# A change to a kernel

A Trainium2 kernel in Tile for eight cores. Each change is traced through the code before it is run; then its result is given, and at the end why.

## The inputs

From the reference program:

~~~python
kernel_name = 'mk_prb_d1_jaxref_r4_0970cb'
_drawn_inputs = setup_float32
def setup_float32(seed: int=0):
    np.random.seed(seed)
    _w = jnp.asarray
    def _L0_attn_setup():
        import jax, jax.numpy as jnp
        import numpy as np
        B, L, D = (2, 512, 256)
        H, HD = (16, 64)
        LD = 64
        key = jax.random.key(0)
        ks = jax.random.split(key, 6)
        s = lambda fan_in: 1.0 / np.sqrt(fan_in)
        x_bld = jax.random.normal(ks[0], (B, L, D), dtype=jnp.float32)
        Wq = jax.random.normal(ks[1], (D, H, HD), dtype=jnp.float32) * s(D)
        Wkv_down = jax.random.normal(ks[2], (D, LD), dtype=jnp.float32) * s(D)
        Wk_up = jax.random.normal(ks[3], (LD, H, HD), dtype=jnp.float32) * s(LD)
        Wv_up = jax.random.normal(ks[4], (LD, H, HD), dtype=jnp.float32) * s(LD)
        Wout = jax.random.normal(ks[5], (H, HD, D), dtype=jnp.float32) * s(H * HD)
        return {'x_bld': x_bld, 'Wq': Wq, 'Wkv_down': Wkv_down, 'Wk_up': Wk_up, 'Wv_up': Wv_up, 'Wout': Wout}
    _L0_attn_in = _L0_attn_setup()
    def _L0_ffn_setup():
        import jax, jax.numpy as jnp
        import numpy as np
        D_MODEL = 256
        key = jax.random.key(0)
        k_x, k_w, k_a1, k_a2 = jax.random.split(key, 4)
        x = jax.random.normal(k_x, (4, 512, D_MODEL), dtype=jnp.float32)
        weight = jax.random.normal(k_w, (D_MODEL, D_MODEL), dtype=jnp.float32) * 0.02
        aux_weight1 = jax.random.normal(k_a1, (D_MODEL, D_MODEL), dtype=jnp.float32) * 0.02
        aux_weight2 = jax.random.normal(k_a2, (D_MODEL, D_MODEL), dtype=jnp.float32) * 0.02
        bias = jnp.zeros((D_MODEL,), dtype=jnp.float32)
        return {'x': x, 'weight': weight, 'aux_weight1': aux_weight1, 'aux_weight2': aux_weight2, 'bias': bias}
    _L0_ffn_in = _L0_ffn_setup()
    _d = {'L0_attn_x_bld': _L0_attn_in['x_bld'], 'L0_attn_Wq': _L0_attn_in['Wq'], 'L0_attn_Wkv_down': _L0_attn_in['Wkv_down'], 'L0_attn_Wk_up': _L0_attn_in['Wk_up'], 'L0_attn_Wv_up': _L0_attn_in['Wv_up'], 'L0_attn_Wout': _L0_attn_in['Wout'], 'L0_ffn_weight': _L0_ffn_in['weight'], 'L0_ffn_aux_weight1': _L0_ffn_in['aux_weight1'], 'L0_ffn_aux_weight2': _L0_ffn_in['aux_weight2'], 'L0_ffn_bias': _L0_ffn_in['bias']}
    _x0 = _d['L0_attn_x_bld']
    _d['L0_attn_x_bld'] = jax.random.normal(jax.random.fold_in(jax.random.key(0), 1), (8, 1024, 256), dtype=_x0.dtype)
    del _x0
    return _d
def setup_float32(seed=0):
    import zlib
    import numpy as np
    out = dict(_drawn_inputs(seed))
    spreads = {'L0_ffn_bias': (0.0, 0.1)}
    factors = {}
    for name, (base, spread) in spreads.items():
        noise = np.random.default_rng([zlib.crc32(name.encode()), seed]).standard_normal(out[name].shape)
        drawn = base * np.exp(spread * noise) if base else spread * noise
        out[name] = jnp.asarray(drawn.astype(out[name].dtype))
    for name, factor in factors.items():
        out[name] = (out[name] * factor).astype(out[name].dtype)
    return out
def setup_inputs():
    return {k: jnp.asarray(v).astype(jnp.bfloat16) for k, v in setup_float32(0).items()}
~~~

## The kernel

This version passes the check below.

~~~python
import concourse.tile as tile
from concourse import bass, mybir
from concourse.libnrt import PhysicalAddress
from concourse.replica_groups import get_dma_mask_from_physical, logical_to_physical_core_id
BF = mybir.dt.bfloat16
F32 = mybir.dt.float32
ACT = mybir.ActivationFunctionType
ALU = mybir.AluOpType
ET = mybir.EngineType
NC = 4
ORDER = (3, 2, 1, 0)
LAST = ORDER[-1]
def input_shard_spec():
    return {"L0_attn_x_bld": (("core_a", "core_b", "hbm"), None, None)}
def kernel(tc, ins, outs):
    nc = tc.nc
    x = ins["L0_attn_x_bld"]
    out = outs[0]
    with (
        tc.sbuf_pool(name="const", bufs=1) as cp,
        tc.sbuf_pool(name="work", bufs=2) as wp,
        tc.sbuf_pool(name="pp", bufs=8) as pp,
        tc.psum_pool(name="ps", bufs=1) as sps,
        tc.psum_pool(name="po", bufs=1) as ops,
        tc.psum_pool(name="pm", bufs=1) as mps,
    ):
        msgs = [[2 * c, 2 * c + 1] for c in ORDER[:-1]] + [[2 * LAST], [2 * LAST + 1]]
        recv = [cp.tile([128, 8, len(m), 256], BF, name=f"recv{i}") for i, m in enumerate(msgs)]
        with tc.collective(replica_groups=[list(range(8))], shared_outs=[r[:] for r in recv], sems=NC + 1) as cc:
            with tc.manual_schedule(engines={ET.PE, ET.Activation, ET.DVE, ET.Pool}):
                body(tc, nc, cc, ins, x, out, recv, cp, wp, pp, sps, ops, mps)
def body(tc, nc, cc, ins, x, out, recv, cp, wp, pp, sps, ops, mps):
    warm = cp.tile([128, 512], BF, name="warm")
    nc.vector.memset(warm[:], 0.0)
    x_sb = cp.tile([128, 8, 256], BF, name="x_sb")
    xr = x[0].rearrange("(t p) d -> p t d", p=128)
    kw_sb = cp.tile([64, 1024], BF, name="kw_sb")
    wv_sb = cp.tile([64, 1024], BF, name="wv_sb")
    wq_sb = cp.tile([128, 2, 1024], BF, name="wq_sb")
    wqr = ins["L0_attn_Wq"].rearrange("(c p) h k -> p c (h k)", p=128)
    wd_sb = cp.tile([128, 2, 2, 64], BF, name="wd_sb")
    wdr = ins["L0_attn_Wkv_down"].rearrange("(c p) l -> p c l", p=128)
    wo_sb = cp.tile([128, 8, 256], BF, name="wo_sb")
    w1_sb = cp.tile([128, 2, 256], BF, name="w1_sb")
    w2_sb = cp.tile([128, 2, 256], BF, name="w2_sb")
    w3_sb = cp.tile([128, 2, 256], BF, name="w3_sb")
    bias_sb = cp.tile([128, 256], BF, name="bias_sb")
    ident = cp.tile([128, 128], BF, name="ident")
    def ld_x(i, eng):
        eng.dma_start(out=x_sb[:, 2 * i:2 * i + 2, :], in_=xr[:, 2 * i:2 * i + 2, :])
    ld_x(3, nc.sync)
    nc.scalar.dma_start(out=kw_sb[:], in_=ins["L0_attn_Wk_up"].rearrange("c h k -> c (h k)"))
    ld_x(0, nc.sync)
    nc.scalar.dma_start(out=wq_sb[:, :, 0:512], in_=wqr[:, :, 0:512])
    ld_x(1, nc.sync)
    nc.scalar.dma_start(out=wd_sb[:, :, 0, :], in_=wdr)
    ld_x(2, nc.sync)
    nc.sync.dma_start(out=wq_sb[:, :, 512:1024], in_=wqr[:, :, 512:1024])
    nc.sync.dma_start(out=wv_sb[:], in_=ins["L0_attn_Wv_up"].rearrange("c h k -> c (h k)"))
    nc.sync.dma_start(out=wo_sb[:], in_=ins["L0_attn_Wout"].rearrange("(j s) k o -> (s k) j o", s=2))
    nc.sync.dma_start(out=w1_sb[:], in_=ins["L0_ffn_weight"].rearrange("(c p) o -> p c o", p=128))
    nc.sync.dma_start(out=w2_sb[:], in_=ins["L0_ffn_aux_weight1"].rearrange("(c p) o -> p c o", p=128))
    nc.sync.dma_start(out=w3_sb[:], in_=ins["L0_ffn_aux_weight2"].rearrange("(c p) o -> p c o", p=128))
    nc.sync.dma_start(out=bias_sb[:], in_=ins["L0_ffn_bias"][None, :].to_broadcast([128, 256]))
    nhalf = cp.tile([128, 2], F32, name="nhalf")
    nc.gpsimd.memset(nhalf[:], -0.5)
    nc.gpsimd.memset(ident[:], 1.0)
    nc.gpsimd.affine_select(out=ident[:], in_=ident[:], pattern=[[-1, 128]], compare_op=ALU.is_equal,
                            fill=0.0, base=0, channel_multiplier=1)
    wkbd = cp.tile([128, 8, 128], BF, name="wkbd")
    wvbd = cp.tile([128, 8, 128], BF, name="wvbd")
    nc.vector.memset(wkbd[:], 0.0)
    nc.vector.memset(wvbd[:], 0.0)
    lat_aug = cp.tile([128, 8, 65], BF, name="lat_aug")
    nc.vector.memset(lat_aug[:, :, 64:65], 1.0)
    flip = [0]
    def stage(shape, dt):
        flip[0] += 1
        n = ("m", "s0", "o", "s1", "s2")[flip[0] % 5]
        return {"m": mps, "o": ops}.get(n, sps).tile(shape, dt, name=n)
    def stage2(shape, dt):
        flip[0] += 1
        return (mps, sps)[flip[0] % 2].tile(shape, dt, name=("m", "s2")[flip[0] % 2])
    def stage_m(shape, dt):
        return ops.tile(shape, dt, name="o")
    def misc(shape, dt):
        return mps.tile(shape, dt, name="m")
    st = cp.tile([128, 8, 6], F32, name="st")
    mv = cp.tile([128, 8, 2], F32, name="mv")
    rstd = cp.tile([128, 8, 1], F32, name="rstd")
    xn = cp.tile([128, 8, 256], BF, name="xn")
    xnT = cp.tile([128, 2, 1024], BF, name="xnT")
    def ln_stats(i):
        for t in (2 * i, 2 * i + 1):
            nc.vector.bn_stats(out=st[:, t, :], in_=x_sb[:, t, :])
            nc.vector.bn_aggr(out=mv[:, t, :], in_=st[:, t, :])
        t2 = slice(2 * i, 2 * i + 2)
        nc.gpsimd.tensor_scalar_add(rstd[:, t2, :], mv[:, t2, 1:2], 1e-5)
        nc.gpsimd.tensor_tensor(out=rstd[:, t2, :], in0=rstd[:, t2, :], in1=nhalf[:, :, None], op=ALU.pow)
    def ln_norm(i, eng):
        for t in (2 * i, 2 * i + 1):
            eng.tensor_scalar(out=xn[:, t, :], in0=x_sb[:, t, :], scalar1=mv[:, t, 0:1],
                              scalar2=rstd[:, t, :], op0=ALU.subtract, op1=ALU.mult)
    def evac(eng, out_, in_):
        if eng == "A":
            nc.scalar.copy(out=out_, in_=in_)
        else:
            nc.vector.tensor_copy(out=out_, in_=in_)
    def xn_t(i, alloc, eng):
        pt = alloc([128, 2, 2, 128], BF)
        for c in range(2):
            for k in range(2):
                nc.tensor.transpose(pt[:, c, k, :], xn[:, 2 * i + k, c * 128:(c + 1) * 128], ident[:])
        evac(eng, xnT[:, :, i * 256:(i + 1) * 256], pt[:].rearrange("p c k q -> p c (k q)"))
    wqT = cp.tile([128, 8, 2, 128], BF, name="wqT")
    wqk = cp.tile([128, 2, 8, 128], BF, name="wqk")
    wvo = cp.tile([128, 8, 256], BF, name="wvo")
    w12T = cp.tile([128, 2, 256], BF, name="w12T")
    w1T = cp.tile([128, 2, 256], BF, name="w1T")
    wf = cp.tile([128, 2, 256], BF, name="wf")
    xf = cp.tile([128, 8, 256], F32, name="xf")
    def kv_t(dst, src, alloc, engs):
        pt = alloc([128, 8, 64], BF)
        for j in range(8):
            nc.tensor.transpose(pt[:, j, :], src[:, j * 128:(j + 1) * 128], ident[0:64, 0:64])
        for a in range(2):
            for s in range(2):
                h = slice(s * 64, s * 64 + 64)
                evac(engs[a], dst[h, 4 * a:4 * a + 4, h], pt[h, 4 * a:4 * a + 4, :])
    def wq_t(jj, alloc, eng):
        pt = alloc([128, 2, 2, 128], BF)
        for k in range(2):
            for c in range(2):
                nc.tensor.transpose(pt[:, k, c, :], wq_sb[:, c, (2 * jj + k) * 128:(2 * jj + k + 1) * 128], ident[:])
        evac(eng, wqT[:, 2 * jj:2 * jj + 2].rearrange("p a b c -> p (a b c)"), pt[:].rearrange("p a b c -> p (a b c)"))
    def wqk_mm(half, c, alloc, eng):
        pw = alloc([128, 4, 128], F32)
        for i in range(4):
            j = 4 * half + i
            nc.tensor.matmul(pw[:, i, :], lhsT=wqT[:, j, c, :], rhs=wkbd[:, j, :], start=True, stop=True)
        evac(eng, wqk[:, c, 4 * half:4 * half + 4, :], pw[:])
    latT = cp.tile([128, 1024], BF, name="latT")
    def lat(i, alloc, engs):
        pl = alloc([128, 384], F32)
        q = slice(i * 256, i * 256 + 256)
        for c in range(2):
            nc.tensor.matmul(pl[:, 0:256], lhsT=wd_sb[:, c, :, :].rearrange("p a l -> p (a l)"),
                             rhs=xnT[:, c, q], start=(c == 0), stop=(c == 1))
        for k in range(2):
            t = 2 * i + k
            for c in range(2):
                nc.tensor.matmul(pl[:, 256 + 64 * k:320 + 64 * k], lhsT=xnT[:, c, t * 128:(t + 1) * 128],
                                 rhs=wd_sb[:, c, 0, :], start=(c == 0), stop=(c == 1))
        evac(engs[0], latT[:, q], pl[:, 0:256])
        evac(engs[1], lat_aug[:, 2 * i:2 * i + 2, 0:64], pl[:, 256:384].rearrange("p (a b) -> p a b", a=2))
    def wvo_mm(i, eng="D"):
        pw = misc([128, 2, 256], F32)
        for k in range(2):
            nc.tensor.matmul(pw[:, k, :], lhsT=wvbd[:, 2 * i + k, :], rhs=wo_sb[:, 2 * i + k, :], start=True, stop=True)
        evac(eng, wvo[:, 2 * i:2 * i + 2], pw[:])
    def w1_t():
        pt = misc([128, 2, 2, 128], BF)
        for c in range(2):
            for k in range(2):
                nc.tensor.transpose(pt[:, k, c, :], w1_sb[:, c, k * 128:(k + 1) * 128], ident[:])
        nc.vector.tensor_copy(out=w1T[:].rearrange("p a b -> p (a b)"), in_=pt[:].rearrange("p a b c -> p (a b c)"))
    def wf_mm(dst, lh, rh):
        pw = misc([128, 2, 256], F32)
        for m in range(2):
            for c in range(2):
                nc.tensor.matmul(pw[:, m, :], lhsT=lh[:, c, m * 128:(m + 1) * 128], rhs=rh[:, c, :],
                                 start=(c == 0), stop=(c == 1))
        nc.vector.tensor_copy(out=dst[:], in_=pw[:])
    hbs = {}
    def ffn_a(i):
        pf = misc([128, 2, 256], F32)
        for k in range(2):
            for c in range(2):
                t = 2 * i + k
                nc.tensor.matmul(pf[:, k, :], lhsT=xnT[:, c, t * 128:(t + 1) * 128], rhs=wf[:, c, :],
                                 start=(c == 0), stop=(c == 1))
        hbs[i] = wp.tile([128, 2, 256], F32, name="hb")
        nc.vector.tensor_add(hbs[i][:], pf[:], bias_sb[:, None, :].to_broadcast([128, 2, 256]))
    def ffn_b(i):
        nc.scalar.activation(out=hbs[i][:], in_=hbs[i][:], func=ACT.Tanh)
        nc.gpsimd.tensor_add(xf[:, 2 * i:2 * i + 2, :], hbs[i][:], x_sb[:, 2 * i:2 * i + 2, :])
    qT = cp.tile([128, NC, 8, 256], BF, name="qT")
    def qproj2(c, j, eng="D", alloc=misc):
        pq = alloc([128, 2, 256], F32)
        for i in range(2):
            for k in range(2):
                nc.tensor.matmul(pq[:, i, :], lhsT=wqk[:, k, j + i, :], rhs=xnT[:, k, c * 256:(c + 1) * 256],
                                 start=(k == 0), stop=(k == 1))
        evac(eng, qT[:, c, j:j + 2, :], pq[:])
    def qproj(c, j, pq):
        for k in range(2):
            nc.tensor.matmul(pq, lhsT=wqk[:, k, j, :], rhs=xnT[:, k, c * 256:(c + 1) * 256],
                             start=(k == 0), stop=(k == 1))
        return lambda: nc.vector.tensor_copy(out=qT[:, c, j, :], in_=pq)
    rall = cp.tile([128, NC, 8, 2, 2], F32, name="rall")
    outt = cp.tile([128, NC, 2, 256], BF, name="outt")
    ons = {c: cp.tile([128, 2, 8, 128], BF, name=f"on{c}") for c in range(NC)}
    oTs = {c: cp.tile([128, 8, 256], BF, name=f"oT{c}") for c in range(NC)}
    def y_half(c, qb):
        py = misc([128, 256], F32)
        for j in range(8):
            nc.tensor.matmul(py[:], lhsT=oTs[c][:, j, qb * 128:(qb + 1) * 128], rhs=wvo[:, j, :],
                             start=(j == 0), stop=(j == 7))
        nc.vector.tensor_add(outt[:, c, qb], py[:], xf[:, 2 * c + qb, :])
    def send(ci, c, tt):
        lo, hi = tt[0] - 2 * c, tt[-1] - 2 * c + 1
        for arm in tc.SwitchCoreId([ET.Pool, ET.SP], n=128):
            me = arm.logical % 8
            base = arm.logical - me
            dst = logical_to_physical_core_id(base, arm.node_id_4)
            dpa = PhysicalAddress.from_phys(dst, node_id=arm.node_id_4)
            if me == 0:
                orr = out.rearrange("b (t p) d -> p b t d", p=128)
                nc.sync.dma_start(out=orr[:, 0, tt[0]:tt[-1] + 1, :], in_=outt[:, c, lo:hi])
            else:
                mask = get_dma_mask_from_physical(arm.pa.phys, dst)
                cc.remote_dma(recv[ci][:, me], outt[:, c, lo:hi], remote_sem=cc.sems[ci],
                              pid=dpa.pnc, routing_id=dpa.rid, dma_engine_mask=mask)
    def receive(ci, tt, engs):
        for arm in tc.SwitchCoreId([ET.Pool, ET.SP, ET.Activation], n=128):
            me = arm.logical % 8
            base = arm.logical - me
            dst = logical_to_physical_core_id(base, arm.node_id_4)
            if me == 0:
                cc.wait_entry_barrier(synchronizes=[recv[ci][:]])
                inc = 0
                for r in range(1, 8):
                    p = logical_to_physical_core_id(base + r, arm.node_id_4)
                    inc += bin(get_dma_mask_from_physical(p, dst)).count("1")
                cc.wait_inc(cc.sems[ci], inc, acquire=[recv[ci][:]])
                orr = out.rearrange("b (t p) d -> p b t d", p=128)
                for i, t in enumerate(tt):
                    engs[i].dma_start(out=orr[:, 1:8, t, :], in_=recv[ci][:, 1:8, i, :])
    sflip = [0]
    def s_part(c, j, g):
        sflip[0] += 1
        n = sflip[0] % (2 if c == LAST else 3)
        sp = sps.tile([128, 2, 512], F32, name=f"s{n}")
        pt = pp.tile([128, 2, 512], BF, name="pt")
        if g < c:
            blocks = [(2 * g, 0, 0), (2 * g + 1, 256, 0)]
            w = 512
        else:
            blocks = [(2 * c, 0, 0), (2 * c + 1, 256, 128)]
            w = 384
        for kb, col, q0 in blocks:
            for s in range(2):
                h = slice(s * 64, s * 64 + 64)
                nc.tensor.matmul(sp[:, s, col:col + 256 - q0], lhsT=latT[h, kb * 128:(kb + 1) * 128],
                                 rhs=qT[h, c, j, q0:256], start=True, stop=True)
        nc.scalar.activation(out=pt[:, :, 0:w], in_=sp[:, :, 0:w], func=ACT.Exp, scale=0.125)
        if g == c:
            v = pt[:].rearrange("p s (b q) -> p s b q", b=2)[:, :, :, 0:128]
            nc.gpsimd.affine_select(out=v, in_=v, pattern=[[0, 2], [0, 2], [1, 128]], compare_op=ALU.is_ge,
                                    fill=0.0, base=0, channel_multiplier=-1)
        return pt, blocks
    pos = {}
    seen = {}
    def pv_part(c, j, pt, blocks):
        first = (c, j) not in pos
        if first:
            pos[c, j] = (misc if c == LAST and j % 2 else stage_m)([128, 2, 2, 65], F32)
            seen[c, j] = 0
        po = pos[c, j]
        for kb, col, q0 in blocks:
            for qb in range(q0 // 128, 2):
                for s in range(2):
                    o = col + qb * 128 - q0
                    nc.tensor.matmul(po[:, qb, s, :], lhsT=pt[:, s, o:o + 128], rhs=lat_aug[:, kb, :],
                                     start=first, stop=True, skip_group_check=True)
                    first = False
        seen[c, j] += 1
        if seen[c, j] == c + 1:
            nc.vector.reciprocal(out=rall[:, c, j], in_=po[:, :, :, 64])
            nc.vector.tensor_mul(ons[c][:, :, j, :].rearrange("p b (s k) -> p b s k", s=2), po[:, :, :, 0:64],
                                 rall[:, c, j][:, :, :, None].to_broadcast([128, 2, 2, 64]))
            return True
        return False
    def tr(items, extra=()):
        pt = misc([128, 2, 2, 256], BF)
        for i, (c, j) in enumerate(items):
            for qb in range(2):
                nc.tensor.transpose(pt[:, 0, i, qb * 128:(qb + 1) * 128], ons[c][:, qb, j, :], ident[:])
        ev = [f(pt[:, 1].bitcast(F32).rearrange("p a b -> p (a b)")) for f in extra]
        for i, (c, j) in enumerate(items):
            nc.vector.tensor_copy(out=oTs[c][:, j, :], in_=pt[:, 0, i, :])
        for e in ev:
            e()
    ws = sps.tile([128, 2, 512], F32, name="s2")
    for _ in range(6):
        nc.tensor.matmul(ws[:, 0, :], lhsT=warm[:, 0:128], rhs=warm[:], start=True, stop=True)
    def dummy(n):
        pd = mps.tile([128, 256], F32, name="m")
        for _ in range(n):
            nc.tensor.matmul(pd[:], lhsT=warm[:, 0:128], rhs=warm[:, 0:256], start=True, stop=True)
    ln_stats(3)
    kv_t(wkbd, kw_sb, stage, "AA")
    wq_t(0, stage, "A")
    wq_t(1, stage, "A")
    ln_stats(0)
    nc.gpsimd.tensor_copy(out=wd_sb[:, :, 1, :], in_=wd_sb[:, :, 0, :])
    ln_norm(3, nc.vector)
    xn_t(3, stage, "A")
    ln_stats(1)
    wqk_mm(0, 0, stage, "A")
    wqk_mm(0, 1, stage, "A")
    ln_norm(0, nc.vector)
    xn_t(0, stage, "A")
    ln_stats(2)
    lat(3, stage, "DD")
    qproj2(3, 0, "A", stage)
    ln_norm(1, nc.vector)
    lat(0, stage, "DD")
    xn_t(1, stage, "A")
    ln_norm(2, nc.vector)
    G = []
    for c in ORDER:
        for j in range(8):
            G += [(c, j, g) for g in [c] + list(range(c))]
    B = [G[i:i + 2] for i in range(0, len(G), 2)]
    nb = len(B)
    start = {c: min(b for b in range(nb) if any(g[0] == c for g in B[b])) for c in ORDER}
    fill = {}
    def L(f, *a):
        return lambda *b: f(*a, *b)
    PRE, MID, POST = 0, 1, 2
    ext = {}
    def put(b, pos, f):
        fill.setdefault((b, pos), []).append(f)
    def place(slots, fs):
        n = len(slots)
        for i, f in enumerate(fs):
            put(*slots[(i * n) // len(fs)], f)
    c1, c2, c3 = (start[c] for c in ORDER[1:])
    put(0, POST, L(lat, 1, misc, "DD"))
    put(0, POST, L(xn_t, 2, stage_m, "D"))
    put(0, POST, L(lat, 2, misc, "DD"))
    put(0, POST, L(wq_t, 2, stage_m, "D"))
    put(1, PRE, L(wq_t, 3, misc, "D"))
    put(1, PRE, L(qproj2, 3, 2, "D", stage_m))
    put(1, POST, L(wqk_mm, 1, 0, misc, "D"))
    put(2, PRE, L(wqk_mm, 1, 1, misc, "D"))
    put(3, POST, L(qproj2, 3, 4))
    put(4, PRE, L(qproj2, 3, 6))
    for k in range(NC - 1):
        for j in range(8):
            ext[ORDER[k], j] = L(qproj, ORDER[k + 1], j)
    place([(b, PRE) for b in range(6, c1 + 1, 2)][:6],
          [L(kv_t, wvbd, wv_sb, misc, "DD"), L(w1_t), L(wvo_mm, 0), L(wf_mm, w12T, w2_sb, w1T), L(wvo_mm, 1),
           L(wf_mm, wf, w12T, w3_sb)])
    sl = [(c1, PRE)]
    for b in range(c1, c2, 3):
        sl += [(b + 1, POST), (b + 2, MID)]
    place(sl, [L(wvo_mm, 2), L(wvo_mm, 3), L(ffn_a, 3), L(ffn_a, 2), L(y_half, 3, 0), L(y_half, 3, 1),
               L(ffn_a, 1), L(ffn_a, 0)])
    for i, d in ((3, 4), (2, 6), (1, 11), (0, 13)):
        put(c1 + d, POST, L(ffn_b, i))
    put(c2 + 2, POST, L(y_half, 2, 0))
    put(c2 + 4, POST, L(y_half, 2, 1))
    put(c3 + 2, MID, L(y_half, 1, 0))
    put(c3 + 3, MID, L(y_half, 1, 1))
    for k, b in ((0, c2), (1, c2 + 7), (2, c3 + 4)):
        c = ORDER[k]
        put(b, POST, L(send, k, c, (2 * c, 2 * c + 1)))
    for k, b in ((0, c2 + 3), (1, c3 + 3), (2, c3 + 5)):
        c = ORDER[k]
        put(b, POST, L(receive, k, (2 * c, 2 * c + 1), (nc.sync, nc.sync)))
    ylast = {}
    def tail_tile():
        if 0 not in ylast:
            ylast[0] = sps.tile([128, 2, 512], F32, name="s2")
        return ylast[0]
    def y_last(j):
        py = tail_tile()[:, 0, :].rearrange("p (b d) -> p b d", b=2)
        for qb in range(2):
            nc.tensor.matmul(py[:, qb, :], lhsT=oTs[LAST][:, j, qb * 128:(qb + 1) * 128], rhs=wvo[:, j, :],
                             start=(j == 0 and qb == 0), stop=(j == 7), skip_group_check=True)
    tsl = [0]
    def tr_last(items):
        pt = tail_tile()[:, 1, :].bitcast(BF)
        for (c, j) in items:
            o = 256 * (tsl[0] % 4)
            tsl[0] += 1
            for qb in range(2):
                nc.tensor.transpose(pt[:, o + qb * 128:o + (qb + 1) * 128], ons[c][:, qb, j, :], ident[:])
            nc.vector.tensor_copy(out=oTs[c][:, j, :], in_=pt[:, o:o + 256])
    pend = {}
    done, older, ys = [], [], []
    b = 0
    while b < nb or pend or done or older or ys:
        if b < nb:
            pend[b] = [(g, s_part(*g)) for g in B[b]]
        pv = sorted(pend.pop(b - 1, []), key=lambda z: (z[0][1], z[0][2] == z[0][0]))
        if b > nb:
            older, done = older + done, []
        last = older and older[0][0] == LAST
        if older and not last:
            tr(older, [ext[d] for d in older if d in ext])
        for j in ys:
            y_last(j)
        ys = []
        for f in fill.pop((b, PRE), []):
            f()
        new = []
        for i in range(2):
            if i < len(pv):
                (g, (pt, blocks)) = pv[i]
                if pv_part(g[0], g[1], pt, blocks):
                    new.append(g[:2])
            if i == 0:
                if last:
                    tr_last(older)
                    ys = [j for (c, j) in older]
                for f in fill.pop((b, MID), []):
                    f()
        done, older = new, done
        for f in fill.pop((b, POST), []):
            f()
        b += 1
    assert not fill, fill
    c = LAST
    for qb in range(2):
        nc.vector.tensor_add(outt[:, c, qb], tail_tile()[:, 0, 256 * qb:256 * qb + 256], xf[:, 2 * c + qb, :])
        send(NC - 1 + qb, c, (2 * c + qb,))
    receive(NC - 1, (2 * c,), (nc.sync,))
    receive(NC, (2 * c + 1,), (nc.scalar,))
~~~

## The check

Each version is built for the chip and then run in the instruction-level simulator with its race detector on. The run must end, and the outputs must be finite and agree with the reference within bounds. A version can fail by a data race, a semaphore race, a deadlock, NaN or inf, wrong values, a read of memory that it has not written, or a refusal by the build. The simulator fills memory that was never written with NaN and refuses most reads of bytes that still belong to an earlier tile. Tile gives a tile its slot at its first write; tiles of one tag take their slots in the order in which the code first writes them, while other ready work may be reordered; a deadlock over slots is found when the kernel is built. The race detector takes semaphore waits and drains, with what follows from them, as order. Queue order serves between TensorE's matmuls and transposes, except in the row-tile case below; on another engine it does not order a compute instruction's write after an earlier compute instruction's read, whatever the distance. It also counts as data races, when nothing orders them, two engines on one PSUM bank and 32-partition quadrant, reads included; two matmuls from different row tiles of one tiling mode into one bank and quadrant; and two Pool instructions in which different Q7 cores both read or both write the same 16 partitions, the cores being counted from each operand's start partition. A wait on an engine's compute instruction covers its earlier compute instructions. Most reads of SBUF or PSUM bytes last written under another tensor's name are refused, padding included.

## Change 1, to the kernel above

~~~diff
--- before.py
+++ after.py
@@ -19,7 +19,7 @@
     with (
         tc.sbuf_pool(name="const", bufs=1) as cp,
         tc.sbuf_pool(name="work", bufs=2) as wp,
-        tc.sbuf_pool(name="pp", bufs=8) as pp,
+        tc.sbuf_pool(name="pp", bufs=10) as pp,
         tc.psum_pool(name="ps", bufs=1) as sps,
         tc.psum_pool(name="po", bufs=1) as ops,
         tc.psum_pool(name="pm", bufs=1) as mps,
@@ -78,13 +78,9 @@
         flip[0] += 1
         n = ("m", "s0", "o", "s1", "s2")[flip[0] % 5]
         return {"m": mps, "o": ops}.get(n, sps).tile(shape, dt, name=n)
-    def stage2(shape, dt):
-        flip[0] += 1
-        return (mps, sps)[flip[0] % 2].tile(shape, dt, name=("m", "s2")[flip[0] % 2])
-    def stage_m(shape, dt):
-        return ops.tile(shape, dt, name="o")
+    bank = ["m"]
     def misc(shape, dt):
-        return mps.tile(shape, dt, name="m")
+        return {"m": mps, "o": ops}[bank[0]].tile(shape, dt, name=bank[0])
     st = cp.tile([128, 8, 6], F32, name="st")
     mv = cp.tile([128, 8, 2], F32, name="mv")
     rstd = cp.tile([128, 8, 1], F32, name="rstd")
@@ -179,24 +175,19 @@
                 t = 2 * i + k
                 nc.tensor.matmul(pf[:, k, :], lhsT=xnT[:, c, t * 128:(t + 1) * 128], rhs=wf[:, c, :],
                                  start=(c == 0), stop=(c == 1))
-        hbs[i] = wp.tile([128, 2, 256], F32, name="hb")
+        hbs[i] = cp.tile([128, 2, 256], F32, name=f"hb{i}")
         nc.vector.tensor_add(hbs[i][:], pf[:], bias_sb[:, None, :].to_broadcast([128, 2, 256]))
     def ffn_b(i):
         nc.scalar.activation(out=hbs[i][:], in_=hbs[i][:], func=ACT.Tanh)
         nc.gpsimd.tensor_add(xf[:, 2 * i:2 * i + 2, :], hbs[i][:], x_sb[:, 2 * i:2 * i + 2, :])
     qT = cp.tile([128, NC, 8, 256], BF, name="qT")
-    def qproj2(c, j, eng="D", alloc=misc):
+    def qproj(c, j, eng="D", alloc=misc):
         pq = alloc([128, 2, 256], F32)
         for i in range(2):
             for k in range(2):
                 nc.tensor.matmul(pq[:, i, :], lhsT=wqk[:, k, j + i, :], rhs=xnT[:, k, c * 256:(c + 1) * 256],
                                  start=(k == 0), stop=(k == 1))
         evac(eng, qT[:, c, j:j + 2, :], pq[:])
-    def qproj(c, j, pq):
-        for k in range(2):
-            nc.tensor.matmul(pq, lhsT=wqk[:, k, j, :], rhs=xnT[:, k, c * 256:(c + 1) * 256],
-                             start=(k == 0), stop=(k == 1))
-        return lambda: nc.vector.tensor_copy(out=qT[:, c, j, :], in_=pq)
     rall = cp.tile([128, NC, 8, 2, 2], F32, name="rall")
     outt = cp.tile([128, NC, 2, 256], BF, name="outt")
     ons = {c: cp.tile([128, 2, 8, 128], BF, name=f"on{c}") for c in range(NC)}
@@ -236,10 +227,7 @@
                 orr = out.rearrange("b (t p) d -> p b t d", p=128)
                 for i, t in enumerate(tt):
                     engs[i].dma_start(out=orr[:, 1:8, t, :], in_=recv[ci][:, 1:8, i, :])
-    sflip = [0]
-    def s_part(c, j, g):
-        sflip[0] += 1
-        n = sflip[0] % (2 if c == LAST else 3)
+    def s_part(c, j, g, n):
         sp = sps.tile([128, 2, 512], F32, name=f"s{n}")
         pt = pp.tile([128, 2, 512], BF, name="pt")
         if g < c:
@@ -264,7 +252,7 @@
     def pv_part(c, j, pt, blocks):
         first = (c, j) not in pos
         if first:
-            pos[c, j] = (misc if c == LAST and j % 2 else stage_m)([128, 2, 2, 65], F32)
+            pos[c, j] = misc([128, 2, 2, 65], F32)
             seen[c, j] = 0
         po = pos[c, j]
         for kb, col, q0 in blocks:
@@ -281,16 +269,11 @@
                                  rall[:, c, j][:, :, :, None].to_broadcast([128, 2, 2, 64]))
             return True
         return False
-    def tr(items, extra=()):
-        pt = misc([128, 2, 2, 256], BF)
-        for i, (c, j) in enumerate(items):
-            for qb in range(2):
-                nc.tensor.transpose(pt[:, 0, i, qb * 128:(qb + 1) * 128], ons[c][:, qb, j, :], ident[:])
-        ev = [f(pt[:, 1].bitcast(F32).rearrange("p a b -> p (a b)")) for f in extra]
-        for i, (c, j) in enumerate(items):
-            nc.vector.tensor_copy(out=oTs[c][:, j, :], in_=pt[:, 0, i, :])
-        for e in ev:
-            e()
+    def tr(c, j):
+        pt = misc([128, 256], BF)
+        for qb in range(2):
+            nc.tensor.transpose(pt[:, qb * 128:(qb + 1) * 128], ons[c][:, qb, j, :], ident[:])
+        nc.vector.tensor_copy(out=oTs[c][:, j, :], in_=pt[:])
     ws = sps.tile([128, 2, 512], F32, name="s2")
     for _ in range(6):
         nc.tensor.matmul(ws[:, 0, :], lhsT=warm[:, 0:128], rhs=warm[:], start=True, stop=True)
@@ -313,63 +296,11 @@
     xn_t(0, stage, "A")
     ln_stats(2)
     lat(3, stage, "DD")
-    qproj2(3, 0, "A", stage)
+    qproj(3, 0, "A", stage)
     ln_norm(1, nc.vector)
     lat(0, stage, "DD")
     xn_t(1, stage, "A")
     ln_norm(2, nc.vector)
-    G = []
-    for c in ORDER:
-        for j in range(8):
-            G += [(c, j, g) for g in [c] + list(range(c))]
-    B = [G[i:i + 2] for i in range(0, len(G), 2)]
-    nb = len(B)
-    start = {c: min(b for b in range(nb) if any(g[0] == c for g in B[b])) for c in ORDER}
-    fill = {}
-    def L(f, *a):
-        return lambda *b: f(*a, *b)
-    PRE, MID, POST = 0, 1, 2
-    ext = {}
-    def put(b, pos, f):
-        fill.setdefault((b, pos), []).append(f)
-    def place(slots, fs):
-        n = len(slots)
-        for i, f in enumerate(fs):
-            put(*slots[(i * n) // len(fs)], f)
-    c1, c2, c3 = (start[c] for c in ORDER[1:])
-    put(0, POST, L(lat, 1, misc, "DD"))
-    put(0, POST, L(xn_t, 2, stage_m, "D"))
-    put(0, POST, L(lat, 2, misc, "DD"))
-    put(0, POST, L(wq_t, 2, stage_m, "D"))
-    put(1, PRE, L(wq_t, 3, misc, "D"))
-    put(1, PRE, L(qproj2, 3, 2, "D", stage_m))
-    put(1, POST, L(wqk_mm, 1, 0, misc, "D"))
-    put(2, PRE, L(wqk_mm, 1, 1, misc, "D"))
-    put(3, POST, L(qproj2, 3, 4))
-    put(4, PRE, L(qproj2, 3, 6))
-    for k in range(NC - 1):
-        for j in range(8):
-            ext[ORDER[k], j] = L(qproj, ORDER[k + 1], j)
-    place([(b, PRE) for b in range(6, c1 + 1, 2)][:6],
-          [L(kv_t, wvbd, wv_sb, misc, "DD"), L(w1_t), L(wvo_mm, 0), L(wf_mm, w12T, w2_sb, w1T), L(wvo_mm, 1),
-           L(wf_mm, wf, w12T, w3_sb)])
-    sl = [(c1, PRE)]
-    for b in range(c1, c2, 3):
-        sl += [(b + 1, POST), (b + 2, MID)]
-    place(sl, [L(wvo_mm, 2), L(wvo_mm, 3), L(ffn_a, 3), L(ffn_a, 2), L(y_half, 3, 0), L(y_half, 3, 1),
-               L(ffn_a, 1), L(ffn_a, 0)])
-    for i, d in ((3, 4), (2, 6), (1, 11), (0, 13)):
-        put(c1 + d, POST, L(ffn_b, i))
-    put(c2 + 2, POST, L(y_half, 2, 0))
-    put(c2 + 4, POST, L(y_half, 2, 1))
-    put(c3 + 2, MID, L(y_half, 1, 0))
-    put(c3 + 3, MID, L(y_half, 1, 1))
-    for k, b in ((0, c2), (1, c2 + 7), (2, c3 + 4)):
-        c = ORDER[k]
-        put(b, POST, L(send, k, c, (2 * c, 2 * c + 1)))
-    for k, b in ((0, c2 + 3), (1, c3 + 3), (2, c3 + 5)):
-        c = ORDER[k]
-        put(b, POST, L(receive, k, (2 * c, 2 * c + 1), (nc.sync, nc.sync)))
     ylast = {}
     def tail_tile():
         if 0 not in ylast:
@@ -389,40 +320,177 @@
             for qb in range(2):
                 nc.tensor.transpose(pt[:, o + qb * 128:o + (qb + 1) * 128], ons[c][:, qb, j, :], ident[:])
             nc.vector.tensor_copy(out=oTs[c][:, j, :], in_=pt[:, o:o + 256])
-    pend = {}
-    done, older, ys = [], [], []
-    b = 0
-    while b < nb or pend or done or older or ys:
-        if b < nb:
-            pend[b] = [(g, s_part(*g)) for g in B[b]]
-        pv = sorted(pend.pop(b - 1, []), key=lambda z: (z[0][1], z[0][2] == z[0][0]))
-        if b > nb:
-            older, done = older + done, []
-        last = older and older[0][0] == LAST
-        if older and not last:
-            tr(older, [ext[d] for d in older if d in ext])
-        for j in ys:
-            y_last(j)
-        ys = []
-        for f in fill.pop((b, PRE), []):
-            f()
-        new = []
-        for i in range(2):
-            if i < len(pv):
-                (g, (pt, blocks)) = pv[i]
-                if pv_part(g[0], g[1], pt, blocks):
-                    new.append(g[:2])
-            if i == 0:
-                if last:
-                    tr_last(older)
-                    ys = [j for (c, j) in older]
-                for f in fill.pop((b, MID), []):
-                    f()
-        done, older = new, done
-        for f in fill.pop((b, POST), []):
-            f()
-        b += 1
-    assert not fill, fill
+    G = []
+    for c in ORDER:
+        for j in range(8):
+            G += [(c, j, g) for g in [c] + list(range(c))]
+    B = [G[i:i + 2] for i in range(0, len(G), 2)]
+    nb = len(B)
+    start = {c: min(b for b in range(nb) if any(g[0] == c for g in B[b])) for c in ORDER}
+    X2PE, PE2X, SW, COL = 0.16, 0.20, 0.217, 0.000513
+    T = {"pe": 9.2, "A": 9.2, "D": 9.8, "Pool": 9.2}
+    rdy = {("q", ORDER[0], 0): 9.2, ("q", ORDER[0], 1): 9.2, ("lat", 3): 9.2, ("lat", 0): 9.8, "xn1": 9.8, "xn3": 9.0,
+           "xn0": 9.0, "wq0": 9.0, "wo": 10.0, "w1": 10.5}
+    free = {"o": 9.2, "m": 9.2, 0: 9.2, 1: 9.2, 2: 9.2}
+    fillers = []
+    def F(name, cols, f, deps, evs, outs, deadline=99):
+        fillers.append(dict(name=name, cost=cols * COL, f=f, deps=deps, evs=evs, outs=outs, dl=deadline))
+    def L(f, *a):
+        return lambda: f(*a)
+    def q_fill(c, j, dl):
+        F(f"q{c}{j}", 1024, L(qproj, c, j), [f"xn{c}", "wqk%d" % (j // 4)] if j >= 4 else [f"xn{c}"], [("D", 0.6)],
+          [("q", c, j), ("q", c, j + 1)], dl)
+    def lat_fill(i):
+        F(f"lat{i}", 768, L(lat, i, misc, "DD"), [f"xn{i}"], [("D", 0.331), ("D", 0.2)], [("lat", i)], 0)
+    c1, c2, c3 = (start[c] for c in ORDER[1:])
+    lat_fill(1)
+    F("xn2", 512, L(xn_t, 2, misc, "D"), [], [("D", 0.331)], ["xn2"], 0)
+    lat_fill(2)
+    F("wqt2", 512, L(wq_t, 2, misc, "D"), [], [("D", 0.331)], ["wqt2"], 2)
+    q_fill(ORDER[0], 2, 2)
+    F("wqt3", 512, L(wq_t, 3, misc, "D"), [], [("D", 0.331)], ["wqt3"], 3)
+    F("wqk10", 512, L(wqk_mm, 1, 0, misc, "D"), ["wqt2", "wqt3"], [("D", 0.598)], ["wqk10"], 4)
+    F("wqk11", 512, L(wqk_mm, 1, 1, misc, "D"), ["wqt2", "wqt3"], [("D", 0.598)], ["wqk1"], 5)
+    q_fill(ORDER[0], 4, 6)
+    q_fill(ORDER[0], 6, 8)
+    F("kvt", 1300, L(kv_t, wvbd, wv_sb, misc, "DD"), ["wo"], [("D", 0.8)], ["wvbd"], 12)
+    F("w1t", 512, L(w1_t), ["w1"], [("D", 0.331)], ["w1T"])
+    F("wvo0", 512, L(wvo_mm, 0), ["wvbd"], [("D", 0.598)], ["wvo0"])
+    F("w12", 1024, L(wf_mm, w12T, w2_sb, w1T), ["w1T"], [("D", 0.598)], ["w12"])
+    F("wvo1", 512, L(wvo_mm, 1), ["wvbd"], [("D", 0.598)], ["wvo1"])
+    F("wf", 1024, L(wf_mm, wf, w12T, w3_sb), ["w12"], [("D", 0.598)], ["wf"])
+    F("wvo2", 512, L(wvo_mm, 2), ["wvbd"], [("D", 0.598)], ["wvo2"])
+    F("wvo3", 512, L(wvo_mm, 3), ["wvbd"], [("D", 0.598)], ["wvo"])
+    for k, j in enumerate((0, 2, 4, 6)):
+        q_fill(ORDER[1], j, c1 + k)
+    for i in ORDER:
+        F(f"ffn{i}", 1024, L(ffn_a, i), ["wf", f"xn{i}"], [("D", 0.598)], [("hb", i)])
+    for n in range(1, NC):
+        if n > 1:
+            for k, j in enumerate((0, 2, 4, 6)):
+                q_fill(ORDER[n], j, start[ORDER[n]] - 3 + k)
+        c = ORDER[n - 1]
+        for qb in range(2):
+            F(f"y{c}{qb}", 2048, L(y_half, c, qb), ["wvo", ("xf", c)] + [("oT", c, j) for j in range(8)],
+              [("D", 0.335)], [("y", c, qb)], start[ORDER[n]] + 4 if n < NC - 1 else 99)
+    def run_evs(pe_end, evs, outs):
+        t = pe_end
+        for e, us in evs:
+            T[e] = max(T[e], pe_end + PE2X) + us
+            t = max(t, T[e])
+        for o in outs:
+            rdy[o] = t
+        return t
+    pvq, nextS = [], 0
+    trq, yq = [], []
+    hbq = list(ORDER)
+    sendq = [(k, ORDER[k]) for k in range(NC - 1)]
+    recvq = []
+    left = {}
+    def housekeeping():
+        if hbq:
+            i = hbq[0]
+            if ("hb", i) in rdy and rdy["hb", i] + 0.3 <= T["A"]:
+                hbq.pop(0)
+                ffn_b(i)
+                T["A"] += 0.52
+                T["Pool"] = max(T["Pool"], T["A"] + 0.18) + 1.1
+                rdy["xf", i] = T["Pool"]
+        if sendq:
+            k, c = sendq[0]
+            if all(("y", c, qb) in rdy and rdy["y", c, qb] + 0.3 <= T["pe"] for qb in range(2)):
+                sendq.pop(0)
+                send(k, c, (2 * c, 2 * c + 1))
+                recvq.append((T["pe"] + 4.5, k, c))
+        if recvq and recvq[0][0] <= T["pe"]:
+            _, k, c = recvq.pop(0)
+            receive(k, (2 * c, 2 * c + 1), (nc.sync, nc.sync))
+    while nextS < nb or pvq or trq or yq or fillers:
+        housekeeping()
+        pe = T["pe"]
+        cand = []
+        if nextS < nb:
+            gs = B[nextS]
+            need = [("q", g[0], g[1]) for g in gs] + [("lat", g[2]) for g in gs]
+            slots = [0, 1] if gs[0][0] == LAST else [0, 1, 2]
+            slots = sorted(slots, key=lambda n: free[n])[:len(gs)]
+            if all(n in rdy for n in need):
+                st = max([pe] + [rdy[n] + X2PE for n in need] + [free[slots[0]] + X2PE, free[slots[-1]] + X2PE - 0.37])
+                cand.append((st - 0.35, 0, st, "S", slots))
+        bk = min(("o", "m"), key=lambda n: free[n])
+        bt = free[bk] + X2PE
+        if pvq:
+            g, pt, blocks, ready = pvq[0]
+            st = max(pe, ready + X2PE, bt if g[:2] not in pos else 0)
+            cand.append((st - 0.15, 1, st, "PV", None))
+        if trq:
+            c, j = trq[0]
+            st = max(pe, rdy["on", c, j] + X2PE, bt if c != LAST else 0)
+            cand.append((st - (0.3 if c == LAST else 0.1), 2, st, "T", None))
+        if yq and "wvo" in rdy:
+            st = max(pe, rdy["oT", LAST, yq[0]] + X2PE, (free[2] + X2PE) if 0 not in ylast else 0)
+            cand.append((st - 0.05, 3, st, "Y", None))
+        for f in fillers:
+            if all(d in rdy for d in f["deps"]):
+                st = max([pe, bt] + [rdy[d] + X2PE for d in f["deps"]])
+                bonus = 1.5 if f["dl"] <= nextS else 0.0
+                cand.append((st - bonus, 4, st, "F", f))
+                break
+        if not cand:
+            raise RuntimeError("scheduler is stuck")
+        _, _, st, kind, arg = min(cand, key=lambda z: z[:3])
+        if kind == "S":
+            t = st + SW / 2
+            for g, n in zip(gs, arg):
+                pt, blocks = s_part(*g, n)
+                diag = g[2] == g[0]
+                t = max(t, free[n] + X2PE) + (0.197 if diag else 0.262)
+                T["A"] = max(T["A"], t + PE2X) + (0.691 if diag else 0.904)
+                free[n] = T["A"]
+                ready = T["A"]
+                if diag:
+                    T["Pool"] = max(T["Pool"], T["A"] + 0.18) + 0.58
+                    ready = T["Pool"]
+                pvq.append((g, pt, blocks, ready))
+            pvq.sort(key=lambda z: (ORDER.index(z[0][0]), z[0][1], z[0][2] == z[0][0]))
+            T["pe"] = t + SW / 2
+            nextS += 1
+        elif kind == "PV":
+            g, pt, blocks, ready = pvq.pop(0)
+            if g[:2] not in pos:
+                bank[0] = bk
+                left[g[:2]] = bk
+                free[bk] = 1e9
+            T["pe"] = st + (0.2 if g[2] == g[0] else 0.266)
+            if pv_part(g[0], g[1], pt, blocks):
+                t = run_evs(T["pe"], [("D", 0.22), ("D", 0.335)], [("on",) + g[:2]])
+                free[left[g[:2]]] = t
+                trq.append(g[:2])
+        elif kind == "T":
+            c, j = trq.pop(0)
+            T["pe"] = st + 0.132
+            if c == LAST:
+                tr_last([(c, j)])
+                yq.append(j)
+            else:
+                bank[0] = bk
+                tr(c, j)
+            t = run_evs(T["pe"], [("D", 0.198)], [("oT", c, j)])
+            if c != LAST:
+                free[bk] = t
+        elif kind == "Y":
+            y_last(yq.pop(0))
+            T["pe"] = st + 0.263
+        else:
+            fillers.remove(arg)
+            bank[0] = bk
+            arg["f"]()
+            T["pe"] = st + arg["cost"]
+            free[bk] = run_evs(T["pe"], arg["evs"], arg["outs"])
+    while sendq or recvq or hbq:
+        T["pe"] += 1.0
+        T["A"] = max(T["A"], T["pe"])
+        housekeeping()
     c = LAST
     for qb in range(2):
         nc.vector.tensor_add(outt[:, c, qb], tail_tile()[:, 0, 256 * qb:256 * qb + 256], xf[:, 2 * c + qb, :])
~~~

### Trace

1. Hunks in order.
 - `pp` `bufs` goes 8 to 10: tag `pt`, 2 KiB per partition each.
 - `stage2` and `stage_m` go; `misc` takes tag `bank[0]`, "m" or "o", one bank each.
 - `hb` moves from `wp` (two slots) to four const tiles `hb0`..`hb3`.
 - The old `qproj` goes; `qproj2` takes its name.
 - `s_part` gets its slot `n` from the caller.
 - `pv_part` takes `misc`.
 - `tr` handles one (c, j) in a `[128, 256]` BF tile.
 - The fixed slot tables (`put`, `place`, `ext`) and the loop give way to a list scheduler that runs in Python while the kernel is traced.

2. Space. `pp` grows by 4 KiB and `hb` by 4 KiB per partition. The large items are `recv` 32 KiB, `on` and `oT` 32, `qT` 16, `pt` 20, `xf` 8, `hb` 8, and about 56 for the rest, so about 172 KiB. The Trainium skill gives about 208 KiB usable. PSUM holds s0, s1, s2 at two banks each plus "o" and "m": exactly 8 banks, unchanged.

3. Names. `st` is reassigned to a float in the scheduler, and `ln_stats` closes over `st`. Does a later call see the float? All four `ln_stats` calls precede the loop and nothing calls it afterwards. `c`, `j`, `g` and `pt` are rebound too, but the helper functions take them as parameters, and `L` binds its arguments in `*a`. `c = LAST` is set again before the tail. `qproj`'s default `alloc=misc` is defined above it. `stage2` and `stage_m` have no user left.

4. Can two open `po` tiles occupy both banks? G lists every group of (c, j) before (c, j+1). Thus an entry of j+1 in `pvq` means that all of j were queued earlier. The sort key `(ORDER.index, j, diag)` pops the rest of j first. At the last one, `seen[c, j] == c + 1` closes the tile and `free[left[g[:2]]] = t`. Only one bank can therefore hold 1e9, and `bk = min(...)` takes the other for fillers and `tr`. At no trace point is a tag re-requested while an accumulator in it is open.

5. Does each filler follow its producers? A filler is a candidate only when its `deps` are keys of `rdy`, and keys are set after `arg["f"]()` has been traced.
 - `wvo3` alone emits "wvo", but `wvo0`..`wvo3` share "wvbd" and the scan breaks at the first ready one, so list order makes it last.
 - `wqk11` emits "wqk1" and follows `wqk10` for the same reason.
 - `q3`, j=2 has only the xn dependency; it reads `wqk` columns 2 and 3, filled by the prologue's half 0. j=4 and 6 require "wqk1".
 - S requires `("q", c, j)` and `("lat", g)`, hence `qT`, `latT` and `lat_aug` are written.
 - `y` requires "wvo", `("xf", c)` and all eight `oT`; "xf" is set only after `ffn_b`.

6. First trips, by the model's numbers. pe=9.2; `lat1` has deadline 0 and key 8.46 against S's 9.61, so it goes first on "o". Then `xn2` goes on "m", and `lat2` on "o" at 11.58 (key 10.08 against S's 10.27). S block 0 follows at 11.97 in slots 0, 1, block 1 at 12.96 in slots 2, 0. At nextS=2, `wqt2` and `q32` go, then S block 2 at 14.76: `pvq` holds six. At nextS=3 `wqt3` goes, then the first PV opens (3, 0) at about 15.7, ahead of S at 16.36.

7. Is there a cycle over `pt`? Exp k writes the k-th `pt` and, with ten slots, waits for an earlier PV. A cycle needs PE to place further S matmuls, which wait for exp k's score slot, ahead of that PV: twelve or so outstanding tiles. No explicit bound on `pvq` exists. The depth is limited by S's own condition, `free[slots[0]] + X2PE` and `free[slots[-1]] + X2PE - 0.37`: S cannot lead the modelled exps by more than the slots, and PVs become ready at those same exps. The hand run peaks at about six. In the middle, a block of c=2 costs ACT 1.6 to 1.8 against about 1.3 on PE, so PV catches up; a burst of four `q` fillers takes about 2.1 of PE, and PVs already open need no new bank. For c=0 a diagonal pair costs ACT 1.38 and PE about 1.0 for S and PV alone, without its transposes and `y_last`. Depth ten does not appear in these estimates, though the middle was not run step by step.

8. Can the scheduler raise "stuck"? `lat1`, `xn2` and `lat2` have no missing root. `q` for c=2, 1, 0 depends on xn and wqk1 only. The y fillers need `hbq` to move, gated by `T["A"]`, which each S advances; `ffn` fillers become ready after `wf`, and PE has idle time well before block 40. Remaining sends, receives and `ffn_b` are drained by the closing loop, which raises `T["A"]`.

9. PSUM content. `po`: the first matmul has `start=first`, clearing the bank's bits; later ones overwrite clear columns and accumulate afterwards. A group starting with a full or a diagonal block is served alike. Only the one tile lives in that bank. Earlier bf16 transposes there leave nothing that survives `start`. `tr` reads exactly the 256 columns it wrote. The scores use row halves 0 and 64, but `s` picks separate banks; `kv_t` on "o" or "m" uses rows 0 to 63 only. So no pair from different row tiles of one tiling mode meets in a bank.

10. Tail tile. S for LAST uses slots `[0, 1]`, and no block mixes c (32, 24, 16, 8 groups, all even). All s2 scores are thus traced before `tail_tile()`. `yq` follows `trq` order, so j=0, whose qb=0 carries `start`, is first; qb=1 finds clear bits and overwrites. `tr_last` is in the tile's other bank, and its copies are ordered by Tile's bank-level dependencies.

11. Collective and `hb`. `send(k)` and `receive(k)` keep indices 0..2, and 3 and 4 stay in the tail; receive k is appended only once send k is traced. Core 0's wait depends on other cores, which never wait for its later work. Four separate `hb` tiles remove slot reuse; DVE writes, ACT rewrites, Pool reads, all under Tile's waits. `wp` is left without tiles, which takes no bytes.

12. Weighing. No race, unwritten read or illegal operand follows from the lines. The riskiest point is slot order: bank reuse is closed by `free[bk] = 1e9`, and `pt` depth by S's wait on `free[slots...]`, the latter by estimate only. The forecast is a pass, with a slot deadlock as the residual risk.

Verdict before the run: it passes the check (chance of passing: 84 in 100).

### Result

The version deadlocked.

~~~text
concourse.bass_interp.DeadlockException: Deadlock detected!
Tile pt_1935 (needed by I-1940, InstActivation from kernel.py::244) is waiting for a slot of tag 'pt' (without tag= or offset=, a tile's tag is its name) of pool 'pp' (bufs=10); all of that tag's slots are held by pt_1445, pt_1503, pt_1511, pt_1656, pt_1664, pt_1691, pt_1699, pt_1906, pt_1914, pt_1927.
Tile s0_1968 (needed by I-1970, InstMatmult from kernel.py::242) is waiting for a slot of tag 's0' (without tag= or offset=, a tile's tag is its name) of pool 'ps' (bufs=1); all of that tag's slots are held by s0_1934.
If the tiles on a line above must be live at the same time, raise bufs= for their tag or give some of them another tag.
Core 0, ins I-1953, InstActivation from kernel.py::244 deadlocked waiting for instruction I-1940, InstActivation from kernel.py::244 to start in instruction I-1953
Core 0, ins I-1954, InstTensorScalarAffineSelect from kernel.py::247 deadlocked waiting for instruction I-1953, InstActivation from kernel.py::244 to complete in instruction I-1954
Core 0, ins I-1954, InstTensorScalarAffineSelect from kernel.py::247 deadlocked waiting for instruction I-1940, InstActivation from kernel.py::244 to start in instruction I-1954
Core 0, ins I-1961, InstActivation from kernel.py::244 deadlocked waiting for instruction I-1953, InstActivation from kernel.py::244 to start in instruction I-1961
Core 0, ins I-1971, InstMatmult from kernel.py::242 deadlocked waiting for instruction I-1970, InstMatmult from kernel.py::242 to start in instruction I-1971
Core 0, ins I-1972, InstMatmult from kernel.py::242 deadlocked waiting for instruction I-1970, InstMatmult from kernel.py::242 to start in instruction I-1972
Core 0, ins I-1973, InstMatmult from kernel.py::242 deadlocked waiting fo
~~~

## Trying a fix

Exp I-1940 needs pt_1935 while ten `pt` tiles hold every slot. Its scores are s0_1934, the only `s0` slot, so matmul I-1970 of s0_1968 waits behind that exp. PE is in order, and the PVs that would free a `pt` were traced after I-1970: a cycle. The new S candidate tests `rdy` and the modelled `free` times, never `len(pvq)`. When both are ready S keys at `st - 0.35`, PV at `st - 0.15`, and an overdue filler at `st - 1.5`, so PVs starve. The old loop popped each block one trip later. Step 7 trusted the modelled times. A repair can cap unread tiles at ten in trace order. The S condition is the one place that adds them; more `bufs` would only move the limit. The message's end is cut.

~~~diff
--- before.py
+++ after.py
@@ -415,5 +415,5 @@
             slots = [0, 1] if gs[0][0] == LAST else [0, 1, 2]
             slots = sorted(slots, key=lambda n: free[n])[:len(gs)]
-            if all(n in rdy for n in need):
+            if len(pvq) + len(gs) <= 10 and all(n in rdy for n in need):
                 st = max([pe] + [rdy[n] + X2PE for n in need] + [free[slots[0]] + X2PE, free[slots[-1]] + X2PE - 0.37])
                 cand.append((st - 0.35, 0, st, "S", slots))
~~~

With the cap, each exp finds at most nine other tiles whose PV is not already ahead of its scores on PE, so its slot wait points only backwards. When the cap blocks S, `pvq` holds at least nine entries and PV is a candidate, so the scheduler cannot get stuck there. Space and banks are unchanged. The remaining risk is the altered later order, or a second fault hidden behind this deadlock; the bank bookkeeping still keeps one accumulator open. Chance of passing: 87 in 100.

The patched version passed the check.

The run confirms that a cap on `pvq` closes the deadlock and shows no second fault; it does not show which key or filler built the lead, and the patched version was not run on a chip. The patch cures the fault for the check. It only puts off a score block that would take the unread tiles past ten, until enough PVs have been traced. The PV key `st - 0.15` is another place to mend; as it stands it bounds nothing.

## Why change 1 failed

The deciding rule comes from the code and the message: under `manual_schedule` the traced order must place the reads that free a slot ahead of any instruction on the same engine that cannot run until that slot is free. Before the change the loop kept this by construction: `pend[b]` was filled and `pend.pop(b - 1, [])` emptied in the same trip, so at most four `pt` tiles awaited their PV, against eight slots.

On a chip. The build stops while the instructions are being ordered, so no program exists and nothing reaches a chip.

The trace in hindsight. Step 7 went wrong. It asked the right question and noted "No explicit bound on `pvq` exists", then closed on "S cannot lead the modelled exps by more than the slots, and PVs become ready at those same exps". Being ready was taken for being issued. Score slots pace S by modelled exps, but an exp in the model never waits for a `pt` slot: `free[n] = T["A"]` is set regardless, so the model runs past ten tiles unnoticed.

"PV catches up", from 1.6 to 1.8 on ACT against about 1.3 on PE, compared engine times for a block of c=2 only and left out the keys at equal start times. Nor does every PV become ready at its exp: for a diagonal block the code sets `ready = T["Pool"]`, after the mask, and a PV that opens an accumulator also waits for `bt`, the modelled bank. The middle was admitted not to be run, and "peaks at about six" came from the first trips only. Step 12 rested the pass on this estimate. The patched version leaves every key and modelled time alone and adds just the bound that step 7 had found missing. Steps 4 and 6 are not contradicted by the results.

To carry over. When a change lets a modelled list scheduler choose the written order, look for a hard bound on tiles produced but not yet consumed, compare it with `bufs`, and compare the candidates' keys at equal start times. A timing model that never waits for a pool's slots does not bound them.
